# A change to a kernel

A Trainium2 kernel in raw Bass for eight cores. Each change is traced through the code before it is run; then its result is given, and at the end why.

## The inputs

From the reference program:

~~~python
kernel_name = 'mk_macaron_d1_jaxref_1024_bb3f45'
def setup_inputs(seed: int = 0):
    np.random.seed(seed)
    _w = jnp.asarray
    def _L0_attn_setup():
        import jax, jax.numpy as jnp
        import numpy as np
        B, S, E, H = (4, 4096, 1024, 16)
        D = E // H
        def _xavier(key, out_f, in_f):
            lim = float(np.sqrt(6.0 / (in_f + out_f)))
            return jax.random.uniform(key, (out_f, in_f), jnp.float32, -lim, lim)
        def _feature_map(t):
            return jax.nn.elu(t) + 1.0
        key = jax.random.key(seed)
        ks = jax.random.split(key, 9)
        x = jax.random.normal(ks[0], (B, S, E), jnp.float32)
        Wq = _xavier(ks[1], E, E)
        Wk = _xavier(ks[2], E, E)
        Wv = _xavier(ks[3], E, E)
        Wo = _xavier(ks[4], E, E)
        bq = jnp.zeros((E,), jnp.float32)
        bk = jnp.zeros((E,), jnp.float32)
        bv = jnp.zeros((E,), jnp.float32)
        bo = jnp.zeros((E,), jnp.float32)
        return {'x': x, 'Wq': Wq, 'bq': bq, 'Wk': Wk, 'bk': bk, 'Wv': Wv, 'bv': bv, 'Wo': Wo, 'bo': bo}
    _L0_attn_in = _L0_attn_setup()
    def _L0_ffn_setup():
        import jax, jax.numpy as jnp
        import numpy as np
        DIM = 1024
        MOE_HID = 512
        SHARED_HID = 2048
        N_EXPERTS = 16
        TOP_K = 2
        NORM_TOPK_PROB = True
        key = jax.random.key(seed)
        ks = jax.random.split(key, 9)
        s = 0.02
        x = jax.random.normal(ks[0], (2, 1024, DIM), dtype=jnp.float32)
        Wg = jax.random.normal(ks[1], (N_EXPERTS, DIM), dtype=jnp.float32) * s
        We_gate = jax.random.normal(ks[2], (N_EXPERTS, MOE_HID, DIM), dtype=jnp.float32) * s
        We_up = jax.random.normal(ks[3], (N_EXPERTS, MOE_HID, DIM), dtype=jnp.float32) * s
        We_down = jax.random.normal(ks[4], (N_EXPERTS, DIM, MOE_HID), dtype=jnp.float32) * s
        Ws_gate = jax.random.normal(ks[5], (SHARED_HID, DIM), dtype=jnp.float32) * s
        Ws_up = jax.random.normal(ks[6], (SHARED_HID, DIM), dtype=jnp.float32) * s
        Ws_down = jax.random.normal(ks[7], (DIM, SHARED_HID), dtype=jnp.float32) * s
        Wsg = jax.random.normal(ks[8], (1, DIM), dtype=jnp.float32) * s
        return {'x': x, 'Wg': Wg, 'We_gate': We_gate, 'We_up': We_up, 'We_down': We_down, 'Ws_gate': Ws_gate, 'Ws_up': Ws_up, 'Ws_down': Ws_down, 'Wsg': Wsg}
    _L0_ffn_in = _L0_ffn_setup()
    _d = {
        "L0_attn_x": _L0_attn_in["x"],
        "L0_attn_Wq": _L0_attn_in["Wq"],
        "L0_attn_bq": _L0_attn_in["bq"],
        "L0_attn_Wk": _L0_attn_in["Wk"],
        "L0_attn_bk": _L0_attn_in["bk"],
        "L0_attn_Wv": _L0_attn_in["Wv"],
        "L0_attn_bv": _L0_attn_in["bv"],
        "L0_attn_Wo": _L0_attn_in["Wo"],
        "L0_attn_bo": _L0_attn_in["bo"],
        "L0_ffn_Wg": _L0_ffn_in["Wg"],
        "L0_ffn_We_gate": _L0_ffn_in["We_gate"],
        "L0_ffn_We_up": _L0_ffn_in["We_up"],
        "L0_ffn_We_down": _L0_ffn_in["We_down"],
        "L0_ffn_Ws_gate": _L0_ffn_in["Ws_gate"],
        "L0_ffn_Ws_up": _L0_ffn_in["Ws_up"],
        "L0_ffn_Ws_down": _L0_ffn_in["Ws_down"],
        "L0_ffn_Wsg": _L0_ffn_in["Wsg"],
    }
    _x0 = _d["L0_attn_x"]
    _d["L0_attn_x"] = jax.random.normal(jax.random.fold_in(jax.random.key(seed), 1), (8, 2048, 1024), dtype=_x0.dtype)
    del _x0
    return _d
~~~

## The kernel

This version passes the check below. Parts that the changes do not touch are left out, as marked.

~~~python
import numpy as np
from contextlib import ExitStack
import concourse.bass as bass
import concourse.mybir as mybir
from concourse.bass_utils import run_bass_kernel_spmd
F32 = mybir.dt.float32
BF16 = mybir.dt.bfloat16
I32 = mybir.dt.int32
AF = mybir.ActivationFunctionType
ALU = mybir.AluOpType
AX = mybir.AxisListType
D = 1024
T = 2048
KC = D // 128
NCH = T // 128
HID = 512
NEXP = 16
LN_EPS = 1e-5
Z_EPS = 1e-6
BIG = 3.0e38
LANES = 3
STEPS = 16
LSTEPS = (16, 16, 15)
NSLOT = 47
NBLK = 48
NYS = (24, 23)
NROW = NSLOT * 128
SKIP = 65536.0
SUNIT = [(s % 4, s // 4) if s < 16 else (s // 4, s % 4) for s in range(64)]
S_ROUTE = (11, 3)
S_PRE = (24, 13)
S_SLOT = ([2] * 3 + [1] * 34 + [0] * 10, [2] * 14 + [1] * 23 + [0] * 10)
R_LG, R_M, R_BE, R_ROW, NRT = 1, 16, 49, 52, 74
def s_first(f, p):
    return S_PRE[f] + sum(S_SLOT[f][:p])
def blk(p):
    step = p // LANES
    return (step, NSLOT - 1 - step, 16 + step)[p % LANES]
def build():
    nc = bass.Bass("TRN2", target_bir_lowering=False)
    x_in = nc.dram_tensor("x_in", [T, D], F32, kind="ExternalInput")
    Wq_d = nc.dram_tensor("Wq_d", [128, KC * D], F32, kind="ExternalInput")
    Wk_d = nc.dram_tensor("Wk_d", [128, KC * D], F32, kind="ExternalInput")
    Wv_d = nc.dram_tensor("Wv_d", [128, KC * D], F32, kind="ExternalInput")
    Wo_d = nc.dram_tensor("Wo_d", [128, KC * D], F32, kind="ExternalInput")
    bq_d = nc.dram_tensor("bq_d", [128, KC], F32, kind="ExternalInput")
    bk_d = nc.dram_tensor("bk_d", [1, D], F32, kind="ExternalInput")
    bv_d = nc.dram_tensor("bv_d", [1, D], F32, kind="ExternalInput")
    bo_d = nc.dram_tensor("bo_d", [1, D], F32, kind="ExternalInput")
    wg_d = nc.dram_tensor("wg_d", [128, KC * 17], F32, kind="ExternalInput")
    WgA = nc.dram_tensor("WgA", [NEXP * 128, 4096], F32, kind="ExternalInput")
    WuA = nc.dram_tensor("WuA", [NEXP * 128, 4096], F32, kind="ExternalInput")
    WdA = nc.dram_tensor("WdA", [NEXP * 128, 4096], F32, kind="ExternalInput")
    Ss_d = nc.dram_tensor("Ss_d", [16, 128, 2048], F32, kind="ExternalInput")
    Wsd_d = nc.dram_tensor("Wsd_d", [128, 16 * D], F32, kind="ExternalInput")
    out = nc.dram_tensor("out", [T, D], F32, kind="ExternalOutput")
    xn_d = nc.dram_tensor("xn_d", [T, D], BF16)
    y_d = nc.dram_tensor("y_d", [NROW, D], F32)
    x1_d = nc.dram_tensor("x1_d", [T, D], F32)
    x2_d = nc.dram_tensor("x2_d", [T, D], F32)
    R1 = 16512
    R2 = R1 + 65536
    W3 = R2 + 32768
    SS = W3 + 73728
    WK = SS + 16384
    def at(name, off, shape, dtype=F32):
        return nc.alloc_sbuf_tensor_at(name, shape, dtype, offset=off)
# ... lines 68 to 72 left out
    wo = at("wo", R2, [128, KC, D], BF16)
# ... lines 74 to 82 left out
    bob = at("bob", W3 + 45056, [128, D])
    xin = [at(f"xin{i}", W3 + 49152 + 4096 * i, [128, D]) for i in range(3)]
    yg = [at(f"yg{i}", W3 + 61440 + 4096 * i, [128, D]) for i in range(3)]
    yg6 = [at(f"yg6_{i}", W3 + 4096 * i, [128, D]) for i in range(6)]
    Qf = [at(f"Qf{i}", W3 + 8192 * i, [128, KC, 512], BF16) for i in range(2)]
    x1r = [at(f"x1r{i}", off, [128, D]) for i, off in
           enumerate((W3 + 32768, W3 + 36864, W3 + 40960, W3 + 69632, WK + 12288, WK))]
    Mw = at("Mw", W3 + 49152, [128, KC, D], BF16)
    KVTbd = at("KVTbd", W3 + 65536, [128, KC, 128], BF16)
    esel = at("esel", W3 + 67584, [16, KC * 128], BF16)
    ss = [at(f"ss{i}", SS + 4096 * i, [128, 2048], BF16) for i in range(4)]
    wk = at("wk", SS, [128, KC, D], BF16)
    ysb = [at(f"ysb{i}", WK + 4096 * i, [128, D]) for i in range(2)]
    hT = at("hT", WK + 8192, [128, 512], BF16)
    ht = at("ht", WK + 9216, [128, 512], BF16)
    sg = at("sg", WK + 10240, [128, 512], BF16)
    xgT = at("xgT", WK + 11264, [128, KC, 128], BF16)
    xg = [at(f"xg{i}", WK + 13312 + 2048 * i, [128, D], BF16) for i in range(3)]
    ssg = at("ssg", WK + 19456, [128, 512], BF16)
    iotaC = at("iotaC", WK + 20992, [128, 32])
# ... lines 103 to 144 left out
    rbf = at("rbf", WK + 18432, [16, 512], BF16)
    ksmat = at("ksmat", WK + 19456, [128, KC, 16], BF16)
    CO = WK + 21504
# ... lines 148 to 171 left out
    with ExitStack() as ctx:
        pb = [ctx.enter_context(nc.psum_tensor(f"pb{i}", [128, 512], F32)) for i in range(8)]
        xtb = pb[2][:, :].bitcast(BF16)
        htb = pb[3][:, :].bitcast(BF16)
        def sem(name):
            return ctx.enter_context(nc.semaphore(name))
        def sems(name, n):
            return [sem(f"{name}{i}") for i in range(n)]
        d_wg, d_bq, d_bo = sem("d_wg"), sem("d_bq"), sem("d_bo")
        d_xn = sem("d_xn")
        d_ss, d_gt, d_up, d_dn = sems("d_ss", 4), sems("d_gt", 3), sems("d_up", 3), sems("d_dn", 3)
        d_wsd, d_wk, d_wv, d_wq, d_wo = sem("d_wsd"), sem("d_wk"), sem("d_wv"), sem("d_wq"), sem("d_wo")
        d_yg, d_yh, d_xin = sems("d_yg", 3), sems("d_yh", 6), sems("d_xin", 6)
        d_xr = [sems("d_xra", 3), sems("d_xrb", 6)]
        d_xst, d_x1r, d_x2s, d_out = sems("d_xst", 3), sems("d_x1r", 6), sems("d_x2s", 6), sems("d_out", 6)
        d_xg, d_ys = sems("d_xg", 3), sems("d_ys", 2)
        s_c, s_nbq, s_es, s_z0 = sem("s_c"), sem("s_nbq"), sem("s_es"), sem("s_z0")
        s_bn, s_mv, s_ve, s_rs = sem("s_bn"), sem("s_mv"), sem("s_ve"), sem("s_rs")
        s_nx, s_xt, s_xe = sem("s_nx"), sem("s_xt"), sem("s_xe")
        s_lg, s_rt, s_rk = sem("s_lg"), sem("s_rt"), sem("s_rk")
        s_xz = sem("s_xz")
        s_ir, s_bh, s_tk = sem("s_ir"), sem("s_bh"), sem("s_tk")
        s_bx, s_bxe, s_g, s_u, s_sl = sem("s_bx"), sem("s_bxe"), sem("s_g"), sem("s_u"), sem("s_sl")
        s_h, s_ht, s_hte, s_d = sem("s_h"), sem("s_ht"), sem("s_hte"), sem("s_d")
        s_y0, s_y1 = sem("s_y0"), sem("s_y1")
        s_sg, s_su, s_ssl, s_hs, s_sd = sem("s_sg"), sem("s_su"), sem("s_ssl"), sem("s_hs"), sem("s_sd")
        s_ex, s_scr, s_xa, s_xb, s_x1 = sem("s_ex"), sem("s_scr"), sem("s_xa"), sem("s_xb"), sem("s_x1")
        s_k, s_kt, s_kr, s_kn, s_ke, s_kf = sem("s_k"), sem("s_kt"), sem("s_kr"), sem("s_kn"), sem("s_ke"), sem("s_kf")
        s_v, s_vv, s_kv, s_ka, s_khl = sem("s_v"), sem("s_vv"), sem("s_kv"), sem("s_ka"), sem("s_khl")
        s_ks, s_ksm, s_kvt, s_m, s_ma, s_md = sem("s_ks"), sem("s_ksm"), sem("s_kvt"), sem("s_m"), sem("s_ma"), sem("s_md")
        s_q, s_qr, s_qn, s_qe, s_qf = sem("s_q"), sem("s_qr"), sem("s_qn"), sem("s_qe"), sem("s_qf")
        s_den, s_da, s_rbf, s_r, s_qz = sem("s_den"), sem("s_da"), sem("s_rbf"), sem("s_r"), sem("s_qz")
        s_o, s_xo, s_x2 = sem("s_o"), sem("s_xo"), sem("s_x2")
        block = ctx.enter_context(nc.Block())
        def wait(e, s, v):
            if v > 0:
                e.wait_ge(s, v)
        def half(ap, n):
            return ap[:, n * 512:(n + 1) * 512]
        def ch(c):
            return slice(c * 128, (c + 1) * 128)
        def over_e(tile, ncol, n):
            return bass.AP(tile, 0, [[tile.shape[1], 128], [1, ncol], [0, n]])
        def over_c(tile, n, ncol):
            return bass.AP(tile, 0, [[tile.shape[1], 128], [0, n], [1, ncol]])
        def v3(tile, a, b):
            return bass.AP(tile, 0, [[tile.shape[1], 128], [b, a], [1, b]])
        LNF = (0, 2)
        def sd_bank(f, c):
            return (6, 0, 4)[min(c, 2) if f == 0 else c % 3]
        def landed(f, l, step):
            if l < 2:
                return 16 * (f * 17 + step + 2)
            return 16 * (f * LSTEPS[l] + step + 1)
        @block.tensor
        def _(e):
            def xt(n, c):
                i = n * 16 + c
                src = xn1[c % 2] if n == 1 else xn_tok[:, c, :]
                e.wait_ge(s_nx, i + 1)
                wait(e, s_xe, i)
                if n == 0 and c == 0:
                    e.wait_ge(s_c, 9)
                if n == 1 and c == 0:
                    e.wait_ge(s_bxe, NSLOT)
                for kc in range(KC):
                    m = e.transpose(xtb[:, ch(kc)], src[:, ch(kc)], identb[:, :])
                m.then_inc(s_xt, 1)
            def lg(f, c):
                e.wait_ge(s_xe, LNF[f] * 16 + c + 1)
                if c == 0 and f == 0:
                    e.wait_ge(d_wg, 16)
                if c == 0 and f == 1:
                    e.wait_ge(s_kvt, 2)
                for kc in range(KC):
                    m = e.matmul(pb[3][:, c * 17:c * 17 + 17], xnT[:, kc, ch(c)], wg[:, kc, :],
                                 start=(kc == 0), stop=(kc == KC - 1))
                m.then_inc(s_lg, 1)
            def rank(f):
                e.wait_ge(s_rt, f * NRT + R_M)
                if f == 1:
                    e.wait_ge(s_x2, 32)
                e.matmul(pb[4][:, 0:272], trib[:, :], rM[:, :], start=True, stop=False)
                for c in range(NCH):
                    m = e.matmul(bass.AP(pb[4], (c + 1) * 16, [[512, 128], [16, 16 - c], [1, 16]]), onesb[:, :],
                                 bass.AP(rM, c * 16, [[272, 128], [0, 16 - c], [1, 16]]),
                                 start=False, stop=(c == NCH - 1))
                m.then_inc(s_rk, 1)
            def row_list(f):
                e.wait_ge(s_rt, f * NRT + R_ROW)
                e.wait_ge(s_bh, f + 1)
                for i in range(32):
                    m = e.matmul(pb[5][:, 0:96], rowA[:, i, :], blkB[:, i, :], start=(i == 0), stop=(i == 31))
                m.then_inc(s_tk, 1)
# ... lines 266 to 282 left out
            def bxt(f, p):
                g = f * NSLOT + p
                e.wait_ge(d_xg[p % 3], 16 * (f * LSTEPS[p % 3] + p // 3 + 1))
                wait(e, s_bxe, g)
                if p == 0:
                    e.wait_ge(s_xe, LNF[f] * 16 + 16)
                for kc in range(KC):
                    m = e.transpose(xtb[:, ch(kc)], xg[p % 3][:, ch(kc)], identb[:, :])
                m.then_inc(s_bx, 1)
# ... lines 292 to 325 left out
            def hid_t(f, p):
                g = f * NSLOT + p
                e.wait_ge(s_h, g + 1)
                wait(e, s_hte, g)
                if p == 0:
                    e.wait_ge(s_rt, f * NRT + R_LG)
                for hc in range(4):
                    m = e.transpose(htb[:, ch(hc)], ht[:, ch(hc)], identb[:, :])
                m.then_inc(s_ht, 1)
# ... lines 335 to 352 left out
            def sh_down(f, c):
# ... lines 354 to 363 left out
                else:
                    e.wait_ge(s_x1, 2 * c if f == 0 else 32 + 2 * (c - 2))
                for n in range(2):
                    for hc in range(16):
# ... lines 368 to 371 left out
            def keys(c):
                e.wait_ge(s_xe, 16 + c + 1)
                if c == 0:
                    e.wait_ge(d_wk, 16)
                    e.wait_ge(s_x1, 4)
                for n in range(2):
                    wait(e, s_kt, 2 * (c - 1) + n + 1)
                    for kc in range(KC):
                        m = e.matmul(pb[n][:, :], xnTa[:, kc, ch(c)], half(wk[:, kc, :], n),
                                     start=(kc == 0), stop=(kc == KC - 1))
                    m.then_inc(s_k, 1)
            def values(c):
                if c == 0:
                    e.wait_ge(d_wv, 16)
                    e.wait_ge(s_x1, 2)
                for n in range(2):
                    wait(e, s_vv, 2 * (c - 1) + n + 1)
                    for kc in range(KC):
                        m = e.matmul(pb[6 + n][:, :], xnTa[:, kc, ch(c)], half(wv[:, kc, :], n),
                                     start=(kc == 0), stop=(kc == KC - 1))
                    m.then_inc(s_v, 1)
            def kv(c):
                e.wait_ge(s_kf, 2 * c + 2)
                e.wait_ge(s_vv, 2 * c + 2)
                if c == 0:
                    e.wait_ge(s_hte, NSLOT)
                for h in range(16):
                    p0, col = 64 * (h % 2), 64 * (h // 2)
                    m = e.matmul(pb[3][p0:p0 + 64, col:col + 64], Vsb[c % 2][:, h * 64:(h + 1) * 64],
                                 Ksb[c % 2][:, h * 64:(h + 1) * 64],
                                 start=(c == 0 and h < 2), stop=(c == NCH - 1 and h >= 14))
                m.then_inc(s_kv, 1)
            def keys_values():
                sh_down(0, 1)
                sh_down(0, 2)
                xt(1, 0)
                for c in range(NCH):
                    keys(c)
                    values(c)
                    if c + 1 < NCH:
                        xt(1, c + 1)
                    if c + 3 < NCH:
                        sh_down(0, c + 3)
                    kv(c)
            def query(t, qc):
# ... lines 417 to 422 left out
                if qc == 0:
                    e.wait_ge(s_xe, 16 + 4 * t + 4)
                for kc in range(KC):
                    m = e.matmul(pb[q % 2][:, :], wq[:, kc, ch(qc)], xnTa[:, kc, t * 512:(t + 1) * 512],
                                 start=(kc == 0), stop=(kc == KC - 1))
                m.then_inc(s_q, 1)
            def ksum():
                e.wait_ge(s_khl, 2)
                e.wait_ge(s_vv, 32)
                for kc in range(KC):
                    e.matmul(pb[6][:, kc:kc + 1], kshi[:, ch(kc)], onesb[:, 0:1], start=True, stop=False)
                    m = e.matmul(pb[6][:, kc:kc + 1], kslo[:, ch(kc)], onesb[:, 0:1], start=False, stop=True)
                m.then_inc(s_ks, 1)
            def kv_out():
                e.wait_ge(s_kvt, 2)
                e.wait_ge(d_wo, 16)
                e.wait_ge(s_x1, 32)
                for kc in range(KC):
                    for n in range(2):
                        wait(e, s_ma if n == 0 else s_md, kc)
                        e.matmul(pb[4 + n][:, :], KVTbd[:, kc, :], half(wo[:, kc, :], n),
                                 start=True, stop=True).then_inc(s_m, 1)
            def denom(t):
                e.wait_ge(s_qf, 8 * t + 8)
                e.wait_ge(s_ksm, 2)
                wait(e, s_qz, 8 * t)
                for kc in range(KC):
                    m = e.matmul(pb[6][0:16, :], ksmat[:, kc, :], Qf[t % 2][:, kc, :],
                                 start=(kc == 0), stop=(kc == KC - 1))
                m.then_inc(s_den, 1)
            def recip_rows(t, k):
                r = 8 * t + k
                e.wait_ge(s_rbf, t + 1)
                wait(e, s_qz, r - 1)
                if r == 0:
                    e.wait_ge(s_es, 1)
                    e.wait_ge(s_vv, 32)
                if k == 1:
                    e.wait_ge(s_da, t + 1)
                e.matmul(pb[7 - k % 2][:, :], esel[:, ch(k)], rbf[:, :], start=True, stop=True).then_inc(s_r, 1)
            def out_proj(t, cc, n):
                c = 4 * t + cc
                if cc == 0 and n == 0:
                    e.wait_ge(s_qz, 8 * t + 8)
                if c == 0:
                    e.wait_ge(s_ma, 8)
                    e.wait_ge(s_md, 8)
                else:
                    e.wait_ge(s_x2, 2 * (c - 1) + n + 1)
                for kc in range(KC):
                    m = e.matmul(pb[4 + n][:, :], Qf[t % 2][:, kc, ch(cc)], half(Mw[:, kc, :], n),
                                 start=(kc == 0), stop=(kc == KC - 1))
                m.then_inc(s_o, 1)
            def out_quarter(t):
                for cc in range(4):
                    for n in range(2):
                        out_proj(t, cc, n)
                        if (cc, n) == (2, 0):
                            xt(2, 4 * t)
                        if (cc, n) == (3, 0):
                            lg(1, 4 * t)
                            xt(2, 4 * t + 1)
                        if t == 2 and 2 * cc + n >= 2:
                            recip_rows(3, 2 * cc + n - 2)
                lg(1, 4 * t + 1)
                if t < 2:
                    denom(t + 1)
                else:
                    recip_rows(3, 6)
                    recip_rows(3, 7)
            def query_quarter(t):
                for qc in range(KC):
                    query(t, qc)
                    if qc >= 2:
                        recip_rows(t - 1, qc - 2)
                    if t >= 2:
                        if qc == 0:
                            xt(2, 4 * t - 6)
                        if qc == 2:
                            lg(1, 4 * t - 6)
                            xt(2, 4 * t - 5)
                        if qc == 4:
                            lg(1, 4 * t - 5)
                recip_rows(t - 1, 6)
                recip_rows(t - 1, 7)
                if t == 3:
                    denom(3)
# ... lines 510 to 563 left out
        def _(e):
            def evac(n, c):
                i = n * 16 + c
                e.wait_ge(s_xt, i + 1)
                dst = xnTa if n == 1 else xnT
                if n == 1:
                    e.wait_ge(s_sd, 2 * (c + 1))
                if n == 2 and c == 0:
                    e.wait_ge(s_m, 16)
                e.activation(dst[:, :, ch(c)], xtb.rearrange("p (k q) -> p k q", q=128), AF.Copy).then_inc(s_xe, 1)
            def s_silu(f, s):
                u = f * 64 + s
                e.wait_ge(s_sg, u + 1)
                wait(e, s_hs, u)
                e.activation(ssg[:, :], pb[6][:, :], AF.Silu).then_inc(s_ssl, 1)
            def blocks(f):
# ... lines 580 to 582 left out
                for p in range(-1, NSLOT + 1):
# ... lines 584 to 590 left out
                    if p + 1 < NSLOT:
                        e.wait_ge(s_bx, g + 2)
                        wait(e, s_u, g + 1)
                        e.activation(xgT[:, :, :], xtb.rearrange("p (k q) -> p k q", q=128),
                                     AF.Copy).then_inc(s_bxe, 1)
                    if p >= 1:
                        e.wait_ge(s_d, 2 * (g - 1) + 1)
                        wait(e, d_ys[(p - 1) % 2], 16 * (f * NYS[(p - 1) % 2] + (p - 1) // 2))
                        e.activation(half(ysb[(p - 1) % 2], 0), pb[4][:, :], AF.Copy).then_inc(s_y0, 1)
                wait(e, s_scr, 8 * f)
                e.activation(ex[:, 0:16], dl[:, :], AF.Exp).then_inc(s_ex, 1)
                e.activation(ex[:, 16:32], l16[:, :], AF.Exp, scale=-1.0).then_inc(s_ex, 1)
            def key_map(c):
                for n in range(2):
                    i = 2 * c + n
                    e.wait_ge(s_kt, i + 1)
                    wait(e, s_kf, i - 1)
                    e.activation(kr[n][:, :], kt[n][:, :], AF.Relu).then_inc(s_kr, 1)
                    e.wait_ge(s_kr, i + 1)
                    e.activation(kt[n][:, :], kt[n][:, :], AF.Relu, scale=-1.0).then_inc(s_kn, 1)
                    e.wait_ge(s_kn, i + 1)
                    e.activation(ke[n][:, :], kt[n][:, :], AF.Exp, scale=-1.0).then_inc(s_ke, 1)
            def query_map(t, qc):
                q = t * 8 + qc
                if q == 0:
                    e.wait_ge(s_kf, 32)
                    e.wait_ge(s_ke, 32)
                    e.wait_ge(s_nbq, 1)
                e.wait_ge(s_q, q + 1)
                wait(e, s_qf, q - 1)
                e.activation(kr[q % 2][:, :], pb[q % 2][:, :], AF.Relu, bias=bq[:, qc:qc + 1]).then_inc(s_qr, 1)
                wait(e, s_qe, q - 1)
                e.activation(kt[q % 2][:, :], pb[q % 2][:, :], AF.Relu, bias=nbq[:, qc:qc + 1],
                             scale=-1.0).then_inc(s_qn, 1)
                e.wait_ge(s_qn, q + 1)
                e.activation(ke[q % 2][:, :], kt[q % 2][:, :], AF.Exp, scale=-1.0).then_inc(s_qe, 1)
# ... lines 627 to 631 left out
            blocks(0)
            for c in range(NCH):
                evac(1, c)
                key_map(c)
            for qc in range(KC):
                query_map(0, qc)
            e.wait_ge(s_x1, 32)
            for kc in range(KC):
                e.wait_ge(s_m, 2 * kc + 1)
                e.activation(Mw[:, kc, 0:512], pb[4][:, :], AF.Copy).then_inc(s_ma, 1)
            for t in range(1, 4):
                for qc in range(KC):
                    query_map(t, qc)
                    if t >= 2 and qc == 0:
                        evac(2, 4 * t - 6)
                    if t >= 2 and qc == 2:
                        evac(2, 4 * t - 5)
                evac(2, 4 * t - 4)
                evac(2, 4 * t - 3)
# ... lines 651 to 663 left out
        def _(e):
            def stats(n, c, src):
# ... lines 666 to 672 left out
                if n < 2:
                    e.bn_stats(st[c % 2][:, 0, :], half(src, 0)).then_inc(s_bn, 1)
                e.bn_stats(st[c % 2][:, 1, :], half(src, 1)).then_inc(s_bn, 1)
                e.wait_ge(s_bn, 2 * i + 2)
                e.bn_aggr(mv[:, c, :], st[c % 2][:, :, :]).then_inc(s_mv, 1)
            def norm(n, c, src):
# ... lines 679 to 691 left out
                e.tensor_scalar(dst, src[:, :], mv[:, c, 0:1], rs[:, c:c + 1],
                                op0=ALU.subtract, op1=ALU.mult).then_inc(s_nx, 1)
            def s_mul(f, s):
                u = f * 64 + s
                j, t = SUNIT[s]
                if u == 64:
                    e.wait_ge(s_q, 32)
                if s == 32:
                    e.wait_ge(d_xn, 256 * (f + 1))
                e.wait_ge(s_su, u + 1)
                e.wait_ge(s_ssl, u + 1)
                e.tensor_mul(hsh[:, j, t * 512:(t + 1) * 512], ssg[:, :], pb[7][:, :]).then_inc(s_hs, 1)
            def route(f):
                b = f * NRT
                e.wait_ge(s_lg, f * 16 + 16)
                if f == 1:
                    e.wait_ge(s_qe, 32)
                    e.wait_ge(s_qf, 32)
                    e.wait_ge(s_r, 32)
                    e.wait_ge(s_den, 4)
                    e.wait_ge(s_ks, 1)
# ... lines 713 to 729 left out
                e.wait_ge(s_rt, b + 1)
                e.tensor_copy(l16[:, :], bass.AP(rL, 16, [[272, 128], [17, 16]])).then_inc(s_rt, 1)
                e.tensor_reduce(m1[:, :], L3, axis=AX.X, op=ALU.max).then_inc(s_rt, 1)
                e.wait_ge(s_rt, b + 3)
# ... lines 734 to 919 left out
            def combine_routed(f, c):
                n = (3, 6)[f]
                x, rows, landed_y = (xin, xin6)[f][c % n], (yg, yg6)[f], (d_yg, d_yh)[f]
                e.wait_ge(d_xr[f][c % n], 16 * (c // n + 1))
                e.wait_ge(landed_y[2 * c % n], 16 * (2 * c // n + 1))
                e.scalar_tensor_tensor(x[:, :], rows[2 * c % n][:, :], sc[:, c:c + 1], x[:, :],
                                       op0=ALU.mult, op1=ALU.add).then_inc(s_xa, 1)
                e.wait_ge(s_xa, f * 16 + c + 1)
                e.wait_ge(landed_y[(2 * c + 1) % n], 16 * ((2 * c + 1) // n + 1))
                e.scalar_tensor_tensor(x[:, :], rows[(2 * c + 1) % n][:, :], s2c[:, c:c + 1], x[:, :],
                                       op0=ALU.mult, op1=ALU.add).then_inc(s_xb, 1)
            def combine_shared(f, c):
                bank = sd_bank(f, c)
                x = xin[c % 3] if f == 0 else xin6[c % 6]
                e.wait_ge(s_xb, f * 16 + c + 1)
                for n in range(2):
                    e.wait_ge(s_sd, f * 32 + 2 * c + n + 1)
                    e.scalar_tensor_tensor(half(x, n), pb[bank + n][:, :], sc[:, 16 + c:17 + c],
                                           half(x, n), op0=ALU.mult, op1=ALU.add).then_inc(s_x1, 1)
            def key_bias(c, n):
                i = 2 * c + n
                e.wait_ge(s_k, i + 1)
                wait(e, s_ke, i - 1)
                if i == 0:
                    e.wait_ge(d_bo, 48)
                e.tensor_tensor(kt[n][:, :], pb[n][:, :], half(bkb, n), op=ALU.add).then_inc(s_kt, 1)
            def value_bias(c, n):
                i = 2 * c + n
                e.wait_ge(s_v, i + 1)
                wait(e, s_kv, c - 1)
                e.tensor_tensor(half(Vsb[c % 2], n), pb[6 + n][:, :], half(bvb, n), op=ALU.add).then_inc(s_vv, 1)
            def key_sum(c, n):
                i = 2 * c + n
                e.wait_ge(s_ke, i + 1)
                wait(e, s_kv, c - 1)
                wait(e, s_ka, c - 1)
                e.tensor_tensor(half(Ksb[c % 2], n), kr[n][:, :], ke[n][:, :], op=ALU.add).then_inc(s_kf, 1)
            def keys_values():
                combine_routed(0, 0)
# ... lines 959 to 980 left out
            def query_sum(t, qc):
                q = t * 8 + qc
                e.wait_ge(s_qe, q + 1)
                if t >= 2 and qc == 0:
                    e.wait_ge(s_o, 8 * (t - 1))
                if q == 0:
                    e.wait_ge(s_v, 32)
                e.tensor_tensor(Qf[t % 2][:, qc, :], kr[q % 2][:, :], ke[q % 2][:, :],
                                op=ALU.add).then_inc(s_qf, 1)
            def recip(t):
                e.wait_ge(s_den, t + 1)
                wait(e, s_rbf, t)
                if t == 0:
                    e.wait_ge(s_kv, 16)
                e.tensor_scalar(dsb[:, :], pb[6][0:16, :], Z_EPS, None, op0=ALU.add).then_inc(s_da, 1)
                e.wait_ge(s_da, t + 1)
                wait(e, s_r, 8 * t)
                with nc.allow_low_precision(reason="a cast of the float32 reciprocal, which the broadcast takes as bf16"):
                    e.reciprocal(rbf[:, :], dsb[:, :]).then_inc(s_rbf, 1)
            def q_scale(t, k):
                e.wait_ge(s_r, 8 * t + k + 1)
                e.wait_ge(s_qf, 8 * t + k + 1)
                if k == 0:
                    e.wait_ge(s_den, t + 1)
                e.tensor_tensor(Qf[t % 2][:, k, :], Qf[t % 2][:, k, :], pb[7 - k % 2][:, :],
                                op=ALU.mult).then_inc(s_qz, 1)
            def resid(c, n):
                e.wait_ge(s_o, 2 * c + n + 1)
                e.wait_ge(s_xo, c + 1)
                e.tensor_tensor(half(x1r[c % 6], n), pb[4 + n][:, :], half(x1r[c % 6], n),
                                op=ALU.add).then_inc(s_x2, 1)
                e.wait_ge(s_x2, 2 * c + n + 1)
                if n == 0:
                    if c == 0:
                        e.wait_ge(s_nx, 32)
                        e.wait_ge(s_ve, 32)
                    e.wait_ge(s_mv, 32 + c - 1)
                    e.bn_stats(st[c % 2][:, 0, :], half(x1r[c % 6], 0)).then_inc(s_bn, 1)
                else:
                    stats(2, c, x1r[c % 6])
            def out_quarter(t):
                for cc in range(4):
                    c = 4 * t + cc
                    resid(c, 0)
                    if cc:
                        norm(2, c - 1, x1r[(c - 1) % 6])
                    if t == 2 and cc >= 1:
                        q_scale(3, 2 * cc - 2)
                    resid(c, 1)
                    if t == 2 and cc >= 1:
                        q_scale(3, 2 * cc - 1)
                norm(2, 4 * t + 3, x1r[(4 * t + 3) % 6])
            def query_quarter(t):
                for qc in range(KC):
                    query_sum(t, qc)
                    if qc >= 2:
                        q_scale(t - 1, qc - 2)
                q_scale(t - 1, 6)
                q_scale(t - 1, 7)
                if t == 3:
                    recip(3)
# ... lines 1042 to 1055 left out
            keys_values()
            e.wait_ge(s_z0, 2)
            e.wait_ge(s_kv, 16)
            for i in range(2):
                e.tensor_copy(KVTbd[64 * i:64 * i + 64, :, 64 * i:64 * i + 64],
                              pb[3][64 * i:64 * i + 64, :].rearrange("p (k q) -> p k q", q=64)).then_inc(s_kvt, 1)
            for qc in range(KC):
                query_sum(0, qc)
            e.wait_ge(s_ks, 1)
            e.wait_ge(s_z0, 3)
            for i in range(2):
                e.tensor_copy(bass.AP(ksmat, 64 * i * 128 + i, [[128, 64], [18, KC]]),
                              pb[6][64 * i:64 * i + 64, 0:KC]).then_inc(s_ksm, 1)
            for kc in range(KC):
                e.wait_ge(s_m, 2 * kc + 2)
                e.tensor_copy(Mw[:, kc, 512:1024], pb[5][:, :]).then_inc(s_md, 1)
            recip(0)
            for t in range(1, 4):
                query_quarter(t)
                out_quarter(t - 1)
                if t < 3:
                    recip(t)
                if t == 3:
                    q_scale(3, 6)
                    q_scale(3, 7)
# ... lines 1081 to 1096 left out
        def _(e):
            last_row = e.to_reg(NEXP * 128 - 1)
            last_tok = e.to_reg(T - 1)
            def rstd(n, c):
                i = n * 16 + c
                e.wait_ge(s_mv, i + 1)
                if n and c == 0:
                    e.wait_ge(s_nx, n * 16)
                e.tensor_scalar(ve[:, c:c + 1], mv[:, c, 1:2], LN_EPS, None, op0=ALU.add).then_inc(s_ve, 1)
                e.wait_ge(s_ve, i + 1)
                e.tensor_tensor(rs[:, c:c + 1], ve[:, c:c + 1], mhalf[:, :], op=ALU.pow).then_inc(s_rs, 1)
            def load_ss(f, j):
                if f == 0 and j >= 4:
                    s = 12 + j - 4 if j < 8 else 4 * (j - 4) + 3
                    e.wait_ge(s_su, s + 1)
                if f == 1 and j < 4:
                    e.wait_ge(s_k, 32)
                if f == 1 and j >= 4:
                    s = 12 + j - 4 if j < 8 else 4 * (j - 4) + 3
                    e.wait_ge(s_su, 64 + s + 1)
                e.dma_start(ss[j % 4][:, :], Ss_d[j, :, :]).then_inc(d_ss[j % 4], 16)
            def fetch(dst, table, b, s):
                e.indirect_dma_start(out=dst[:, :], out_offset=None, in_=table[:, :],
                                     in_offset=bass.IndirectOffsetOnAxis(ap=idx[:, b:b + 1], axis=0),
                                     bounds_check=last_row, oob_is_err=False).then_inc(s, 16)
            def load_gate(f, p):
                l = p % LANES
                if p >= LANES:
                    e.wait_ge(s_g, f * NSLOT + p - LANES + 1)
                fetch(wgt[l], WgA, blk(p), d_gt[l])
            def load_up(f, p):
                l = p % LANES
                if p >= LANES:
                    e.wait_ge(s_u, f * NSLOT + p - LANES + 1)
                fetch(wup[l], WuA, blk(p), d_up[l])
            def load_down(f, p):
                l = p % LANES
                if p >= LANES:
                    e.wait_ge(s_d, 2 * (f * NSLOT + p - LANES + 1))
                fetch(wdn[l], WdA, blk(p), d_dn[l])
            def rows_in(f, p):
                if p == 0:
                    e.wait_ge(s_xz, f + 1)
                if p >= LANES:
                    e.wait_ge(s_bx, f * NSLOT + p - LANES + 1)
                b = blk(p)
                e.indirect_dma_start(out=xg[p % 3][:, :], out_offset=None, in_=xn_d[:, :],
                                     in_offset=bass.IndirectOffsetOnAxis(ap=tok[:, b:b + 1], axis=0),
                                     bounds_check=last_tok, oob_is_err=False).then_inc(d_xg[p % 3], 16)
            def first_experts(part):
                if part == 0:
                    e.dma_start(wgt[0][:, :], WgA[0:128, :]).then_inc(d_gt[0], 16)
                    e.dma_start(wup[0][:, :], WuA[0:128, :]).then_inc(d_up[0], 16)
                if part == 1:
                    e.dma_start(wdn[0][:, :], WdA[0:128, :]).then_inc(d_dn[0], 16)
                    e.dma_start(wgt[1][:, :], WgA[1920:2048, :]).then_inc(d_gt[1], 16)
                if part == 2:
                    e.dma_start(wup[1][:, :], WuA[1920:2048, :]).then_inc(d_up[1], 16)
                    e.dma_start(wdn[1][:, :], WdA[1920:2048, :]).then_inc(d_dn[1], 16)
            def ss_after(f, lo, hi):
                for s in range(lo, hi):
                    j, t = SUNIT[s]
                    if t == 3 and j + 4 < 16:
                        load_ss(f, j + 4)
            def dispatch(f):
                if f == 1:
                    e.wait_ge(s_m, 16)
                    e.wait_ge(s_r, 32)
                    e.wait_ge(s_o, 32)
                    e.wait_ge(d_x2s[4], 32)
# ... lines 1167 to 1198 left out
            def load_wsd(i):
                q = slice(i * 4096, i * 4096 + 4096)
                e.dma_start(wsd[:, q], Wsd_d[:, q]).then_inc(d_wsd, 16)
# ... lines 1202 to 1221 left out
            def gather(f, q):
# ... lines 1223 to 1229 left out
                if q >= n:
                    e.wait_ge(s_xa if (q - n) % 2 == 0 else s_xb, f * 16 + (q - n) // 2 + 1)
                i = k * 16 + c
                e.indirect_dma_start(out=rows[:, :], out_offset=None, in_=y_d[:, :],
# ... lines 1234 to 1245 left out
            e.iota(iotaD[:, :], pattern=[[-1, 16]], base=16, channel_multiplier=0,
                   allow_small_or_imprecise_dtypes=True).then_inc(s_c, 1)
            e.iota(iotaJ[:, :], pattern=[[128, 16]], base=0, channel_multiplier=0,
                   allow_small_or_imprecise_dtypes=True).then_inc(s_c, 1)
            e.iota(iotaB[:, :], pattern=[[128, 48]], base=0, channel_multiplier=0,
                   allow_small_or_imprecise_dtypes=True).then_inc(s_c, 1)
            e.iota(iotaP[:, :], pattern=[[0, 1]], base=0, channel_multiplier=1,
                   allow_small_or_imprecise_dtypes=True).then_inc(s_c, 1)
            e.iota(iotaC[:, :], pattern=[[0, 2], [1, 16]], base=-NCH, channel_multiplier=0,
                   allow_small_or_imprecise_dtypes=True).then_inc(s_c, 1)
            e.wait_ge(s_c, 10)
            for c in range(NCH):
# ... lines 1258 to 1267 left out
            def kacc(c):
                e.wait_ge(s_kf, 2 * c + 2)
                if c == 0:
                    e.tensor_copy(Kacc[:, :], Ksb[0][:, :]).then_inc(s_ka, 1)
                else:
                    e.wait_ge(s_ka, c)
                    e.tensor_tensor(Kacc[:, :], Kacc[:, :], Ksb[c % 2][:, :], op=ALU.add).then_inc(s_ka, 1)
# ... lines 1275 to 1286 left out
                    e.dma_start(wq.rearrange("p k o -> p (k o)"), Wq_d[:, :]).then_inc(d_wq, 16)
                if c:
                    kacc(c - 1)
            e.wait_ge(s_sd, 32)
            e.dma_start(wo.rearrange("p k o -> p (k o)"), Wo_d[:, :]).then_inc(d_wo, 16)
            e.wait_ge(s_xb, 16)
            for i in range(3):
                e.wait_ge(d_xst[i], 16 * ((18 - i) // 3))
            e.memset(KVTbd[:, :, :], 0.0).then_inc(s_z0, 1)
            e.memset(esel[:, :], 0.0).then_inc(s_z0, 1)
            e.wait_ge(s_z0, 2)
            e.affine_select(out=bass.AP(esel, 0, [[KC * 128, 16], [128, KC], [64, 2], [1, 64]]),
                            in_=bass.AP(esel, 0, [[KC * 128, 16], [128, KC], [64, 2], [1, 64]]),
                            compare_op=ALU.not_equal, fill=1.0, base=0,
                            pattern=[[-2, KC], [-1, 2], [0, 64]], channel_multiplier=1).then_inc(s_es, 1)
            kacc(NCH - 1)
            e.wait_ge(s_ka, 16)
            e.wait_ge(s_xt, 32)
            e.tensor_copy(kshi[:, :], Kacc[:, :]).then_inc(s_khl, 1)
            e.wait_ge(s_khl, 1)
            e.tensor_tensor(kslo[:, :], Kacc[:, :], kshi[:, :], op=ALU.subtract).then_inc(s_khl, 1)
            e.wait_ge(s_kv, 16)
            e.memset(ksmat[:, :, :], 0.0).then_inc(s_z0, 1)
            for j in range(4):
                load_ss(1, j)
            def resid_bias(c):
                e.wait_ge(d_x1r[c % 6], 16 * (c // 6 + 1))
                e.tensor_tensor(x1r[c % 6][:, :], x1r[c % 6][:, :], bob[:, :], op=ALU.add).then_inc(s_xo, 1)
            for c in range(4):
                resid_bias(c)
            for c in range(NCH):
                rstd(2, c)
                if c + 4 < NCH:
                    resid_bias(c + 4)
                if c == 8:
                    e.wait_ge(s_q, 32)
                    first_experts(1)
            e.wait_ge(s_o, 32)
            first_experts(0)
            for i in range(6):
                e.wait_ge(d_x2s[i], 16 * ((21 - i) // 6))
            e.wait_ge(s_nx, 48)
            first_experts(2)
            blocks(1)
# ... lines 1331 to 1333 left out
        def _(e):
            def blocks(f):
                for p in range(NSLOT):
                    g = f * NSLOT + p
                    b = blk(p)
                    e.wait_ge(s_y0, g + 1)
                    e.wait_ge(s_y1, g + 1)
                    if f and p < 2:
                        e.wait_ge(d_yg[p], 16 * 11)
                        e.wait_ge(d_yg[2], 16 * 10)
                    e.dma_start(y_d[b * 128:(b + 1) * 128, :], ysb[p % 2][:, :]).then_inc(d_ys[p % 2], 16)
            def rows_out(c):
                e.dma_start(xn_d[c * 128:(c + 1) * 128, :], xn_tok[:, c, :]).then_inc(d_xn, 16)
# ... lines 1347 to 1359 left out
            for c in range(3):
                e.dma_start(xin[c][:, :], x_in[c * 128:(c + 1) * 128, :]).then_inc(d_xr[0][c], 16)
            e.dma_start(bkb[:, :], bass.AP(bk_d, 0, [[0, 128], [1, D]])).then_inc(d_bo, 16)
            e.dma_start(bvb[:, :], bass.AP(bv_d, 0, [[0, 128], [1, D]])).then_inc(d_bo, 16)
            e.dma_start(bob[:, :], bass.AP(bo_d, 0, [[0, 128], [1, D]])).then_inc(d_bo, 16)
            for c in range(NCH):
                e.wait_ge(s_x1, 2 * c + 2)
# ... lines 1367 to 1376 left out
            for c in range(6):
                if c == 4:
                    e.wait_ge(s_kv, 16)
                if c == 5:
                    e.wait_ge(s_ks, 1)
                e.dma_start(x1r[c][:, :], x1_d[c * 128:(c + 1) * 128, :]).then_inc(d_x1r[c], 16)
            for c in range(NCH):
                e.wait_ge(s_x2, 2 * c + 2)
                e.dma_start(x2_d[c * 128:(c + 1) * 128, :], x1r[c % 6][:, :]).then_inc(d_x2s[c % 6], 16)
                if c == 0:
                    for l in range(LANES):
                        e.wait_ge(d_xg[l], 16 * LSTEPS[l])
                if c >= 1:
# ... lines 1390 to 1392 left out
                    if b + 6 < NCH:
                        e.wait_ge(d_x2s[b % 6], 16 * (b // 6 + 1))
                        e.dma_start(x1r[b % 6][:, :], x1_d[(b + 6) * 128:(b + 7) * 128, :]).then_inc(d_x1r[b % 6], 16)
            e.wait_ge(s_nx, 48)
            rows_out(NCH - 1)
# ... lines 1398 to 1415 left out
    def arr(name):
        return np.asarray(inputs[name], dtype=f)
    def rows(wt):
        k = wt.shape[0] // 128
        return np.ascontiguousarray(wt.reshape(k, 128, wt.shape[1]).transpose(1, 0, 2).reshape(128, -1))
    def experts(w):
        n_e, o, i = w.shape
        return np.ascontiguousarray(w.transpose(0, 2, 1).reshape(n_e, i // 128, 128, o)
                                    .transpose(0, 2, 1, 3).reshape(n_e * 128, -1))
    def shared_in(w):
        return w.reshape(16, 128, KC, 128).transpose(0, 3, 2, 1).reshape(16, 128, D)
# ... lines 1427 to 1451 left out
def kernel(**inputs):
    in_maps = _stage(inputs)
    nc = build()
    res = run_bass_kernel_spmd(nc, in_maps, core_ids=list(range(8)))
    out = np.stack([np.asarray(r["out"]) for r in res.results], axis=0)
    return np.ascontiguousarray(out.astype(np.float32))
~~~

## The check

Each version is built for the chip and then run in the instruction-level simulator with its race detector on. The run must end, and the outputs must be finite and agree with the reference within bounds. A version can fail by a data race, a semaphore race, a deadlock, NaN or inf, wrong values, a read of memory that it has not written, or a refusal by the build. The simulator fills memory that was never written with NaN and refuses most reads of bytes that still belong to an earlier tile. The race detector takes semaphore waits and drains, with what follows from them, as order. Queue order serves between TensorE's matmuls and transposes, except in the row-tile case below; on another engine it does not order a compute instruction's write after an earlier compute instruction's read, whatever the distance. It also counts as data races, when nothing orders them, two engines on one PSUM bank and 32-partition quadrant, reads included; two matmuls from different row tiles of one tiling mode into one bank and quadrant; and two Pool instructions in which different Q7 cores both read or both write the same 16 partitions, the cores being counted from each operand's start partition. A wait on an engine's compute instruction covers its earlier compute instructions. Most reads of SBUF or PSUM bytes last written under another tensor's name are refused, padding included.

## Change 1, to the kernel above

~~~diff
--- before.py
+++ after.py
@@ -90,6 +90,8 @@
     Mw = at("Mw", W3 + 49152, [128, KC, D], BF16)
     KVTbd = at("KVTbd", W3 + 65536, [128, KC, 128], BF16)
     esel = at("esel", W3 + 67584, [16, KC * 128], BF16)
+    bo3 = at("bo3", W3 + 67584, [128, D], BF16)
+    sel3 = at("sel3", WK + 19712, [128, 128], BF16)
     ss = [at(f"ss{i}", SS + 4096 * i, [128, 2048], BF16) for i in range(4)]
     wk = at("wk", SS, [128, KC, D], BF16)
     ysb = [at(f"ysb{i}", WK + 4096 * i, [128, D]) for i in range(2)]
@@ -186,6 +188,7 @@
         d_xst, d_x1r, d_x2s, d_out = sems("d_xst", 3), sems("d_x1r", 6), sems("d_x2s", 6), sems("d_out", 6)
         d_xg, d_ys = sems("d_xg", 3), sems("d_ys", 2)
         s_c, s_nbq, s_es, s_z0 = sem("s_c"), sem("s_nbq"), sem("s_es"), sem("s_z0")
+        s_b3, s_s3 = sem("s_b3"), sem("s_s3")
         s_bn, s_mv, s_ve, s_rs = sem("s_bn"), sem("s_mv"), sem("s_ve"), sem("s_rs")
         s_nx, s_xt, s_xe = sem("s_nx"), sem("s_xt"), sem("s_xe")
         s_lg, s_rt, s_rk = sem("s_lg"), sem("s_rt"), sem("s_rk")
@@ -201,7 +204,7 @@
         s_ks, s_ksm, s_kvt, s_m, s_ma, s_md = sem("s_ks"), sem("s_ksm"), sem("s_kvt"), sem("s_m"), sem("s_ma"), sem("s_md")
         s_q, s_qr, s_qn, s_qe, s_qf = sem("s_q"), sem("s_qr"), sem("s_qn"), sem("s_qe"), sem("s_qf")
         s_den, s_da, s_rbf, s_r, s_qz = sem("s_den"), sem("s_da"), sem("s_rbf"), sem("s_r"), sem("s_qz")
-        s_o, s_xo, s_x2 = sem("s_o"), sem("s_xo"), sem("s_x2")
+        s_o, s_x2 = sem("s_o"), sem("s_x2")
         block = ctx.enter_context(nc.Block())
         def wait(e, s, v):
             if v > 0:
@@ -219,6 +222,8 @@
         LNF = (0, 2)
         def sd_bank(f, c):
             return (6, 0, 4)[min(c, 2) if f == 0 else c % 3]
+        def kv_bank(kc):
+            return (4, 2)[kc % 2]
         def landed(f, l, step):
             if l < 2:
                 return 16 * (f * 17 + step + 2)
@@ -437,10 +442,11 @@
                 e.wait_ge(s_kvt, 2)
                 e.wait_ge(d_wo, 16)
                 e.wait_ge(s_x1, 32)
+                e.wait_ge(s_xe, 32)
                 for kc in range(KC):
                     for n in range(2):
-                        wait(e, s_ma if n == 0 else s_md, kc)
-                        e.matmul(pb[4 + n][:, :], KVTbd[:, kc, :], half(wo[:, kc, :], n),
+                        wait(e, s_ma if n == 0 else s_md, kc - 1)
+                        e.matmul(pb[kv_bank(kc) + n][:, :], KVTbd[:, kc, :], half(wo[:, kc, :], n),
                                  start=True, stop=True).then_inc(s_m, 1)
             def denom(t):
                 e.wait_ge(s_qf, 8 * t + 8)
@@ -467,12 +473,14 @@
                 if c == 0:
                     e.wait_ge(s_ma, 8)
                     e.wait_ge(s_md, 8)
+                    e.wait_ge(s_b3, 6)
+                    e.wait_ge(s_s3, 4)
                 else:
                     e.wait_ge(s_x2, 2 * (c - 1) + n + 1)
                 for kc in range(KC):
-                    m = e.matmul(pb[4 + n][:, :], Qf[t % 2][:, kc, ch(cc)], half(Mw[:, kc, :], n),
-                                 start=(kc == 0), stop=(kc == KC - 1))
-                m.then_inc(s_o, 1)
+                    e.matmul(pb[4 + n][:, :], Qf[t % 2][:, kc, ch(cc)], half(Mw[:, kc, :], n),
+                             start=(kc == 0), stop=False)
+                e.matmul(pb[4 + n][:, :], sel3[:, :], half(bo3, n), start=False, stop=True).then_inc(s_o, 1)
             def out_quarter(t):
                 for cc in range(4):
                     for n in range(2):
@@ -638,7 +646,7 @@
             e.wait_ge(s_x1, 32)
             for kc in range(KC):
                 e.wait_ge(s_m, 2 * kc + 1)
-                e.activation(Mw[:, kc, 0:512], pb[4][:, :], AF.Copy).then_inc(s_ma, 1)
+                e.activation(Mw[:, kc, 0:512], pb[kv_bank(kc)][:, :], AF.Copy).then_inc(s_ma, 1)
             for t in range(1, 4):
                 for qc in range(KC):
                     query_map(t, qc)
@@ -1006,7 +1014,7 @@
                                 op=ALU.mult).then_inc(s_qz, 1)
             def resid(c, n):
                 e.wait_ge(s_o, 2 * c + n + 1)
-                e.wait_ge(s_xo, c + 1)
+                e.wait_ge(d_x1r[c % 6], 16 * (c // 6 + 1))
                 e.tensor_tensor(half(x1r[c % 6], n), pb[4 + n][:, :], half(x1r[c % 6], n),
                                 op=ALU.add).then_inc(s_x2, 1)
                 e.wait_ge(s_x2, 2 * c + n + 1)
@@ -1068,7 +1076,7 @@
                               pb[6][64 * i:64 * i + 64, 0:KC]).then_inc(s_ksm, 1)
             for kc in range(KC):
                 e.wait_ge(s_m, 2 * kc + 2)
-                e.tensor_copy(Mw[:, kc, 512:1024], pb[5][:, :]).then_inc(s_md, 1)
+                e.tensor_copy(Mw[:, kc, 512:1024], pb[kv_bank(kc) + 1][:, :]).then_inc(s_md, 1)
             recip(0)
             for t in range(1, 4):
                 query_quarter(t)
@@ -1293,7 +1301,7 @@
             for i in range(3):
                 e.wait_ge(d_xst[i], 16 * ((18 - i) // 3))
             e.memset(KVTbd[:, :, :], 0.0).then_inc(s_z0, 1)
-            e.memset(esel[:, :], 0.0).then_inc(s_z0, 1)
+            e.memset(bo3[:, :], 0.0).then_inc(s_z0, 1)
             e.wait_ge(s_z0, 2)
             e.affine_select(out=bass.AP(esel, 0, [[KC * 128, 16], [128, KC], [64, 2], [1, 64]]),
                             in_=bass.AP(esel, 0, [[KC * 128, 16], [128, KC], [64, 2], [1, 64]]),
@@ -1309,16 +1317,23 @@
             e.memset(ksmat[:, :, :], 0.0).then_inc(s_z0, 1)
             for j in range(4):
                 load_ss(1, j)
-            def resid_bias(c):
-                e.wait_ge(d_x1r[c % 6], 16 * (c // 6 + 1))
-                e.tensor_tensor(x1r[c % 6][:, :], x1r[c % 6][:, :], bob[:, :], op=ALU.add).then_inc(s_xo, 1)
-            for c in range(4):
-                resid_bias(c)
+            e.memset(sel3[:, :], 0.0).then_inc(s_s3, 1)
+            e.wait_ge(s_s3, 1)
+            for r in (32, 64, 96):
+                e.memset(sel3[r:r + 1, :], 1.0).then_inc(s_s3, 1)
+            e.tensor_copy(bo3[32:64, :], bob[32:64, :]).then_inc(s_b3, 1)
+            e.tensor_copy(bo3[64:128, :], bob[64:128, :]).then_inc(s_b3, 1)
+            e.wait_ge(s_b3, 2)
+            e.tensor_tensor(bob[64:128, :], bob[64:128, :], bo3[64:128, :], op=ALU.subtract).then_inc(s_b3, 1)
+            e.wait_ge(s_b3, 3)
+            e.tensor_copy(bo3[64:128, :], bob[64:128, :]).then_inc(s_b3, 1)
+            e.wait_ge(s_b3, 4)
+            e.tensor_tensor(bob[96:128, :], bob[96:128, :], bo3[96:128, :], op=ALU.subtract).then_inc(s_b3, 1)
+            e.wait_ge(s_b3, 5)
+            e.tensor_copy(bo3[96:128, :], bob[96:128, :]).then_inc(s_b3, 1)
             for c in range(NCH):
                 rstd(2, c)
-                if c + 4 < NCH:
-                    resid_bias(c + 4)
-                if c == 8:
+                if c == 11:
                     e.wait_ge(s_q, 32)
                     first_experts(1)
             e.wait_ge(s_o, 32)
~~~

### Trace

1. Hunks in order.
 - New names: `bo3` [128, 1024] BF16 at W3+67584, the same address as `esel` [16, 1024] BF16, and `sel3` [128,128] BF16 at WK+19712.
 - Semaphores: `s_b3` and `s_s3` are added and `s_xo` is dropped.
 - `kv_bank(kc)` returns 4 or 2, so `kv_out` alternates banks 4/5 and 2/3. It adds `s_xe >= 32` and relaxes the evacuation wait to kc-1.
 - `out_proj` gets a ninth matmul `sel3` x `bo3` and, at c = 0, waits on `s_b3 >= 6` and `s_s3 >= 4`.
 - The two `Mw` evacuations use `kv_bank`.
 - `resid` waits on `d_x1r` instead of `s_xo`.
 - - Pool: `memset(esel)` becomes `memset(bo3)`, `resid_bias` is removed, `sel3` is built by memsets and `bo3` from `bob`, and `first_experts(1)` moves from c == 8 to c == 11.

2. Addresses. `bo3` covers W3+67584 to W3+69632, where `x1r[3]` begins. `KVTbd` ends at W3+67584. Both neighbours stay clear. `sel3` covers WK+19712 to 19968. `ksmat` ends at 19456+256 = 19712 and `rbf` ends at 19456. `ssg` covers 19456 to 20480 and overlaps `sel3`. Its first-layer use is over, because the chain to `s_kv >= 16` lies after the first shared expert. Its second-layer start lies in the omitted parts of `shared`, so that is left open.

3. `kv_out` banks. kc=0 uses pb[4], pb[5]; kc=1 uses pb[2], pb[3]; kc=2 returns to pb[4] and waits `s_ma >= 1` (n=0) or `s_md >= 1` (n=1), which is the evacuation of kc=0. kc=7 writes pb[2] and waits on 6, the evacuation of kc=5. The relaxed count is exact. ScalarE waits `s_m >= 2*kc+1` and VectorE `2*kc+2`, which match the n=0 and n=1 matmuls.

4. Are banks 2 and 3 free then? Bank 2 holds `xtb`; its transposes for n=1 end with index 31, and their last evacuation raises `s_xe` to 32, which is the added wait. Bank 3 was accumulated by `kv` and read into `KVTbd`; `s_kvt >= 2` covers both reads. Later, `xt(2, 0)` first appears in `out_quarter(0)` at cc=2, behind `out_proj` c=0, which waits `s_ma >= 8` and `s_md >= 8`. `lg(1,0)` follows in the same queue. No collision is found.

5. Does the changed `resid` lose an order? Loads of `x1r[c % 6]` raise `d_x1r[c % 6]` by 16 each; chunk 0 needs 16, chunk 6 needs 32 and chunk 15 needs 16*3 = 48 on slot 3. The reload waits for the previous `d_x2s`. The removed Pool instructions were the only printed writers between load and `resid`, so the direct wait is sufficient.

6. Pool's new sequence for `sel3`: the full memset raises `s_s3` to 1 and is waited on, then three one-row memsets at starts 32, 64, 96 raise it to 4. They write disjoint rows. For `bo3`: two copies on 32:64 and 64:128 (count 2), subtract in `bob[64:128]` (3), copy (4), subtract `bob[96:128]` (5), copy (6). Each dependent one has its wait, so the Trainium skill's warning that consecutive Pool instructions do not order the Q7 cores is respected.
 The values: row 32 holds the high part, row 64 the second part, row 96 the third. `sel3` is one on those three rows, so the product adds about the full bias. `bob` was loaded by DMA under its own name.

7. Which name last wrote the bytes at W3+67584 on partitions 0 to 15? In the old code `e.memset(esel[:, :], 0.0)` wrote them, so the following select read its own tensor. In the new code `e.memset(bo3[:, :], 0.0)` writes all 128 partitions and 2048 bytes there. The next instruction on them is
 `e.affine_select(out=bass.AP(esel, ...), in_=bass.AP(esel, ...), compare_op=ALU.not_equal, fill=1.0, ...)`.
 Its `in_` is `esel`, 16 partitions, [[128, 8],[64, 2],[1, 64]], which is 1024 elements: the whole of `esel`. `e.wait_ge(s_z0, 2)` orders the instruction after the memset, so this is no race, but the bytes were last written as `bo3`.

8. Could another write under the name `esel` come between or before? The printed Pool code writes `esel` only as the select's own output. An earlier write would not help, since the memset of `bo3` is later. The sequence memset, wait, select is fully printed. The read therefore meets bytes owned by another tensor's name, which the stated check refuses, even though the value zero would be the intended one.

9. A second place of the same kind: after the select, partitions 0 to 15 were last written as `esel`, and the Pool copies rewrite only `bo3[32:64]` and `bo3[64:128]`. `e.matmul(pb[4 + n][:, :], sel3[:, :], half(bo3, n), ...)` reads all 128 partitions of `bo3`, rows 0 to 15 among them. Arithmetically `sel3` is zero there and `esel` holds 0 or 1, so the sum is unharmed, but the read crosses names again. `recip_rows` reads `esel` bytes written as `esel` and is fine.

10. The widened memset itself: it now covers all partitions, where `yg[1]` (W3+65536 to 69632) lived. `KVTbd`'s memset, just before, already covered 128 partitions of that buffer, and `s_xb >= 16` precedes both. VectorE's last read of `yg` is closed by that wait.

11. Deadlock: `first_experts(1)` at c == 11 waits `s_q >= 32`, reached in `query_quarter(3)` before `out_quarter(2)` computes chunk 11. `out_proj` c=0 needs `s_b3` and `s_s3`, which Pool raises before `rstd(2, 0)`, and nothing of that building waits on `s_o`. No cycle appears.

12. Weighing: orders, banks, counts and arithmetic hold in the printed lines. The select's read of `esel` over bytes last written as `bo3` happens on every schedule, before any output projection; the matmul's read of `bo3` repeats it. The `ssg` and `sel3` overlap stays unseen and would come later. The forecast is a refusal of a read of bytes that hold another tensor's data, first at the `affine_select`.

Verdict before the run: it reads memory that it has not written, or goes out of bounds (chance of passing: 9 in 100).

### Result

The version read memory that it had not written, or went out of bounds.

~~~text
RuntimeError: Attempt to read data for sbuf tensor esel_92 (id: 55) accessed memory that's potentially conflicting with
  - bo3_93 (line 67, 
~~~

## Trying a fix

Step 7 found it: `esel_92` is read by `affine_select` over bytes that `memset(bo3[:, :], 0.0)` wrote as `bo3_93`; step 9 found a second read across names. The message is cut after line 67. One owner for both reads is a repair. Separately, Pool's unwaited `sel3[96:97]` memset and `bo3[64:128]` copy let different cores write partitions 96 to 111.

~~~diff
--- before.py
+++ after.py
@@ -90,6 +90,6 @@
     Mw = at("Mw", W3 + 49152, [128, KC, D], BF16)
     KVTbd = at("KVTbd", W3 + 65536, [128, KC, 128], BF16)
-    esel = at("esel", W3 + 67584, [16, KC * 128], BF16)
-    bo3 = at("bo3", W3 + 67584, [128, D], BF16)
+    esel = at("esel", W3 + 67584, [128, KC * 128], BF16)
+    bo3 = esel
     sel3 = at("sel3", WK + 19712, [128, 128], BF16)
     ss = [at(f"ss{i}", SS + 4096 * i, [128, 2048], BF16) for i in range(4)]
@@ -466,5 +466,5 @@
                 if k == 1:
                     e.wait_ge(s_da, t + 1)
-                e.matmul(pb[7 - k % 2][:, :], esel[:, ch(k)], rbf[:, :], start=True, stop=True).then_inc(s_r, 1)
+                e.matmul(pb[7 - k % 2][:, :], esel[0:16, ch(k)], rbf[:, :], start=True, stop=True).then_inc(s_r, 1)
             def out_proj(t, cc, n):
                 c = 4 * t + cc
@@ -1322,4 +1322,5 @@
             for r in (32, 64, 96):
                 e.memset(sel3[r:r + 1, :], 1.0).then_inc(s_s3, 1)
+            e.wait_ge(s_s3, 4)
             e.tensor_copy(bo3[32:64, :], bob[32:64, :]).then_inc(s_b3, 1)
             e.tensor_copy(bo3[64:128, :], bob[64:128, :]).then_inc(s_b3, 1)
~~~

One 128-row tensor now owns the memset, select, bias rows and both matmul reads. The row length stays 1024, so the select's pattern holds, and `esel[0:16]` keeps the contraction at 16 rows. Zero rows of `sel3` cancel the selector. The wait for `s_s3` at 4 follows its four increments, so it cannot block. The main remaining risk is `sel3` inside `ssg`, whose second-layer start is left out, and other names placed near WK+19712. Chance of passing: 77 in 100.

The patched version passed the check.

The run confirms that one owner for the bytes at `W3 + 67584` satisfies the check; the patched version was not run on a chip. For the refused read the program does as before: same addresses and values, so only the check is quieted. The wait on `s_s3` at 4 adds a real order that no run tested alone; placed before the `bo3[32:64]` copy, it also holds that copy, for which the earlier wait on `s_s3` at 1 is enough. The change keeps all its parts.

## Why change 1 failed

The deciding rule is the check's: most reads of bytes last written under another tensor's name are refused, the select's among them. Before the change, `e.memset(esel[:, :], 0.0)` gave the select bytes of its own name. By the code only the checker objects to this read: the memset is ordered before the select, and the bytes read are the intended zeros. A chip was not run.

For the Pool pair, which no run reported, the rule is that two Pool instructions in which different Q7 cores both read or both write the same 16 partitions need an order between them, such as a wait; here both write.

The trace in hindsight. Step 7 decided it, and step 8 shows no write between. Step 6 is false where it finds the Pool order respected. Nothing orders the memset of `sel3[r:r + 1, :]` at r = 96 before the copy into `bo3[64:128, :]`. Counted from the start partitions, core 0 writes partition 96 in the first and core 2 writes partitions 96 to 111 in the second, which the check counts as a data race. Step 12 is false for the same reason where it says that the orders hold. The refused run ended before these instructions; the patched version puts `e.wait_ge(s_s3, 4)` between them.

Step 9 named a second read across names, by the matmul on `half(bo3, n)`. The failing run stopped earlier, so that read was not run. The patched version lacks it, since `bo3` and `esel` are now one tensor.

Step 2 left the `ssg` and `sel3` overlap open because `shared` is unprinted. The patched version keeps both addresses and passed, so the check found no fault there; no chip was run.

To carry over. When a new tensor is laid over an old one and takes over its initialising memset, check every later read under the old name, including the `in_` of an in-place select, and reads under the new name of rows the old name wrote. Between Pool instructions, count the Q7 cores from each operand's start partition: disjoint tensors can still meet on the same 16 partitions.
